# A change to a kernel

A Trainium2 kernel in raw Bass. Each change is traced through the code before it is run; then its result is given, and at the end why.

## The inputs

From the reference program:

~~~python
kernel_name = 'mk_perceiver_d1_seqx_r4_843d24'
~~~

The reference program's inputs, by name, type and shape:

~~~text
x: float32 [32, 64, 256]
ctx_768: float32 [32, 1601, 192]
L0_xattn_Wq: float32 [256, 1024]
L0_xattn_Wkv: float32 [192, 2048]
L0_xattn_Wproj: float32 [1024, 256]
L0_xattn_bproj: float32 [256]
L0_attn_W_in: float32 [1024, 256]
L0_attn_conv_w: float32 [512, 4]
L0_attn_conv_b: float32 [512]
L0_attn_W_xproj: float32 [33, 512]
L0_attn_A_log: float32 [16]
L0_attn_D_param: float32 [512]
L0_attn_W_out: float32 [256, 512]
L0_ffn_gW1: float32 [256, 256]
L0_ffn_gb1: float32 [256]
L0_ffn_gW2: float32 [8, 256]
L0_ffn_gb2: float32 [8]
L0_ffn_eW1: float32 [8, 1024, 256]
L0_ffn_eb1: float32 [8, 1024]
L0_ffn_eW2: float32 [8, 256, 1024]
L0_ffn_eb2: float32 [8, 256]
~~~

## The kernel

This version passes the check below. Parts that the changes do not touch are left out, as marked.

~~~python
from contextlib import ExitStack
import numpy as np
import concourse.bass as bass
from concourse import mybir
F32 = mybir.dt.float32
F16 = mybir.dt.float16
ALU = mybir.AluOpType
ACT = mybir.ActivationFunctionType
AX_X = mybir.AxisListType.X
P = 128
B, T, C = 32, 64, 256
J, CTX = 1601, 192
H, DK = 16, 64
HP = H // 2
PAIR_TOK = 2 * T
NPAIR = B // 2
# ... lines 17 to 20 left out
SCALE = DK ** -0.5
EPS = 1e-5
DI, DS, DC = 512, 16, 4
# ... lines 24 to 30 left out
class LayerNorm:
    def __init__(self, nc, ctx, tag, X, ident, psum, xT, nhalf, xn=None):
        def sb(name, shape):
            return ctx.enter_context(nc.sbuf_tensor(f"{tag}_{name}", shape, F32))
        def sem(name):
            return ctx.enter_context(nc.semaphore(f"{tag}_{name}"))
        self.X, self.ident, self.psum, self.xT, self.nhalf = X, ident, psum, xT, nhalf
        self.stats = sb("stats", [P, NPAIR, 6])
        self.diff = sb("diff", [P, NPAIR])
        self.var = sb("var", [P, NPAIR])
        self.mean = sb("mean", [P, NPAIR])
        self.rstd = sb("rstd", [P, NPAIR])
        self.xn = xn if xn is not None else sb("xn", [P, NPAIR, C])
        self.stats_done = sem("stats_done")
        self.var_done = sem("var_done")
        self.rstd_done = sem("rstd_done")
# ... lines 47 to 49 left out
        self.kept = sem("kept")
    def statistics(self, dve):
        st = self.stats
        with dve.Fori(0, NPAIR // 8) as i:
            for u in range(8):
                n = i * 8 + u
                dve.bn_stats(st[:, bass.ds(n, 1), :].rearrange("p a s -> p (a s)"),
                             self.X[:, bass.ds(n, 1), :].rearrange("p a c -> p (a c)")).then_inc(self.stats_done, 1)
        dve.wait_ge(self.stats_done, NPAIR)
        dve.tensor_tensor(self.diff[:, :], st[:, :, 1], st[:, :, 4], ALU.subtract).then_inc(self.stats_done, 1)
        dve.tensor_tensor(self.mean[:, :], st[:, :, 1], st[:, :, 4], ALU.add).then_inc(self.stats_done, 1)
        dve.tensor_tensor(self.var[:, :], st[:, :, 2], st[:, :, 5], ALU.add).then_inc(self.stats_done, 1)
        dve.wait_ge(self.stats_done, NPAIR + 1)
        dve.scalar_tensor_tensor(self.rstd[:, :], self.diff[:, :], 0.25, self.diff[:, :], ALU.mult,
                                 ALU.mult).then_inc(self.stats_done, 1)
        dve.wait_ge(self.stats_done, NPAIR + 4)
        dve.tensor_scalar(self.mean[:, :], self.mean[:, :], 0.5, None, ALU.mult).then_inc(self.stats_done, 1)
        dve.scalar_tensor_tensor(self.diff[:, :], self.var[:, :], 1.0 / C, self.rstd[:, :], ALU.mult,
                                 ALU.add).then_inc(self.stats_done, 1)
        dve.wait_ge(self.stats_done, NPAIR + 6)
        dve.tensor_scalar(self.var[:, :], self.diff[:, :], EPS, None, ALU.add).then_inc(self.var_done, 1)
    def vector(self, dve):
        self.statistics(dve)
        dve.wait_ge(self.rstd_done, 1)
        for n in range(NPAIR):
            dve.tensor_scalar(self.xn[:, n, :], self.X[:, n, :], self.mean[:, n:n + 1], self.rstd[:, n:n + 1],
                              ALU.subtract, ALU.mult).then_inc(self.normed, 1)
    def gpsimd(self, pool):
        pool.wait_ge(self.var_done, 1)
        pool.tensor_tensor(self.rstd[:, :], self.var[:, :], self.nhalf[:, :], ALU.pow).then_inc(self.rstd_done, 1)
    def turn(self, pe, g):
        pe.wait_ge(self.normed, 2 * g + 2)
        if g >= 4:
            pe.wait_ge(self.kept, g - 3)
# ... lines 84 to 88 left out
    def keep(self, act, g):
        act.wait_ge(self.turned, g + 1)
        act.activation(self.xT[:, :, 2 * g * P:(2 * g + 2) * P].rearrange("p k (n t) -> p k n t", n=2),
                       bank(self.psum, 4 + g % 4).rearrange("p (n k t) -> p k n t", n=2, k=2),
                       ACT.Copy).then_inc(self.kept, 1)
    def tensor(self, pe):
        for g in range(NPAIR // 2):
            self.turn(pe, g)
    def scalar(self, act):
        for g in range(NPAIR // 2):
# ... lines 99 to 101 left out
        half = Q0[:, :, :, :].rearrange("p s b n -> p (s b n)")
# ... lines 103 to 127 left out
def build(nc, a, out):
    with ExitStack() as top:
        def sem(name):
            return top.enter_context(nc.semaphore(name))
        def tensor_in(ctx):
            def sb(name, shape, dt=F32):
                return ctx.enter_context(nc.sbuf_tensor(name, shape, dt))
            return sb
        sb = tensor_in(top)
        psum = top.enter_context(nc.psum_tensor("psum", [P, 8 * 512], F32))
        X = sb("X", [P, NPAIR, C])
        ident = sb("ident", [P, P])
        nhalf = sb("nhalf", [P, NPAIR])
        xT = sb("xT", [P, 2, B * T + 2 * PAIR_TOK])
        XS = nc.dram_tensor("x_rows", (B * T, C), F32, kind="Internal").ap()
        with ExitStack() as mid:
            Q0 = tensor_in(mid)("Q0", [P, 4, 2, H * T], F16)
            ss = StateSpaceWeights(Q0, sem)
            attention(nc, a, sem, tensor_in, psum, X, ident, nhalf, xT, Q0, ss)
            state_space(nc, a, sem, tensor_in, psum, X, ident, nhalf, xT, XS, ss)
        experts(nc, a, out, sem, tensor_in, psum, X, ident, nhalf, xT)
# ... lines 149 to 155 stand in the diff
        qT = sb("qT", [P, HP, 2, PAIR_TOK], F16)
        Q = [Q0, sb("Q1", [P, 4, 2, H * T], F16)]
        yN = [sb(f"yN{i}", [P, JN, 2 * CTX], F16) for i in range(2)]
        yT = [sb(f"yT{i}", [P, 3, J + 1], F16) for i in range(2)]
        JH = 801
        PIECES, RING = 8, 3
        stage = [sb(f"stage{i}", [P, JH]) for i in range(RING)]
        prob = sb("prob", [P, J])
        ph = sb("ph", [P, JN * P], F16)
        pl = sb("pl", [P, JN * P], F16)
        hT = [sb(f"hT{i}", [P, JN, P], F16) for i in range(2)]
        lT = [sb(f"lT{i}", [P, JN, P], F16) for i in range(2)]
        Olo = sb("Olo", [P, CTX])
        Oh = [sb(f"Oh{i}", [P, 3 * P], F16) for i in range(2)]
        OT = sb("OT", [P, HP, 2, 3, P], F16)
        R = [sb(f"R{i}", [P, 2, 4, PAIR_TOK], F16) for i in range(2)]
        mx = sb("mx", [P, 4])
        nb = sb("nb", [P, 2])
        den = sb("den", [P, 4])
        rden = sb("rden", [P, 4])
        bpr = sb("bpr", [P, C])
# ... lines 177 to 188 stand in the diff
        psS = psum[:, 0:2048]
        psP = bank(psum, 4, C)
        psT = bank(psum, 5)
        psO = bank(psum, 6)
        psM = bank(psum, 7)
        wk_flat = WkD[:, :, :, :, :].rearrange("p w g h n -> p w (g h n)")
        CUTS = HP // 2
        def fold_bank(n):
            return bank(psum, 4 + n % 3).rearrange("p (g c) -> p g c", c=C)
# ... lines 198 to 231 left out
        NT = 16 * NPAIR
        BEHIND = 2
        def place(G):
            p, t = divmod(G, 16)
            b, tt = divmod(t, HP)
# ... lines 237 to 241 left out
        def half_cols(part):
            return slice(0, JH) if part % 2 == 0 else slice(JH, J)
        block = ctx.enter_context(nc.Block())
        @block.sync
        def _(sp):
            def load(K):
                be, part = divmod(K, PIECES)
                s, done = stage[K % RING], loaded[K % RING]
# ... lines 250 to 252 left out
                if part < 2:
                    cols = half_cols(part)
                    sp.dma_start(s[:, 0:cols.stop - cols.start], yt[0:P, cols]).then_inc(done, 16)
                elif part < 4:
                    cols = half_cols(part)
                    sp.dma_start(s[0:C1, 0:cols.stop - cols.start], yt[P:CTX, cols]).then_inc(done, 16)
                    sp.dma_start(s[C1:P, 0:cols.stop - cols.start], yt[P:CTX, cols]).then_inc(done, 16)
                elif part < 7:
                    m = 4 * (part - 4)
# ... lines 262 to 274 stand in the diff
            sp.dma_start(Wpr, a["Wproj"].rearrange("(g p) n -> p g n", p=P)).then_inc(wpr_in, 16)
# ... lines 276 to 281 stand in the diff
            def turn_o(G):
                p, t, b, tt = place(G)
                sp.wait_ge(o_kept, G + 1)
                if p:
                    sp.wait_ge(valued, 2 * (p - 1) + tt // 4 + 1)
                sp.dma_start_transpose(OT[:, tt, b, :, :], Oh[G % 2][:, :]).then_inc(o_turned[G % 2], 16)
            for G in range(NT + BEHIND + 1):
# ... lines 289 to 300 left out
                elif G < NT - 4:
                    if G == B * PIECES - PIECES - 2:
                        sp.wait_ge(scored, 2 * 16 * (NPAIR - 1))
# ... lines 304 to 307 left out
        def _(pool):
            def cut(K):
# ... lines 310 to 313 left out
                if be >= 2 and part == 0:
                    pool.wait_ge(scored, 2 * HP * (be - 1))
                if be >= 2 and part == 4:
                    pool.wait_ge(summed, HP * (be - 1))
                pool.wait_ge(loaded[K % RING], loaded_by(K))
                if part < 4:
                    cols = half_cols(part)
                    v = s[:, 0:cols.stop - cols.start]
                    if part < 2:
                        pool.tensor_copy(T_[:, 0, cols], v).then_inc(hi_cut, 1)
                        pool.wait_ge(hi_cut, K + 1)
                        pool.tensor_tensor(T_[:, 2, cols], v, T_[:, 0, cols], ALU.subtract).then_inc(piece_cut, 1)
                    else:
                        pool.tensor_copy(T_[:, 1, cols], v).then_inc(hi_cut, 1)
                        pool.wait_ge(hi_cut, K + 1)
                        pool.tensor_tensor(T_[0:C1, 1, cols], v[0:C1, :], T_[0:C1, 1, cols], ALU.subtract).then_inc(piece_cut, 1)
                else:
                    m, w, r = 4 * (part - 4), (4, 4, 4, 1)[part - 4], JR if part == 7 else P
                    v = s[0:r, 0:w * CTX].rearrange("p (m c) -> p m c", c=CTX)
                    pool.tensor_copy(N_[0:r, m:m + w, 0:CTX], v).then_inc(hi_cut, 1)
# ... lines 334 to 341 stand in the diff
            for G in range(NT):
                p, t = divmod(G, 16)
                if t == 8:
                    if p == 0:
# ... lines 346 to 373 stand in the diff
                    for h2 in range(2):
                        for w in range(2):
                            ins = pe.matmul(ps[:, (2 * c + h2) * P:(2 * c + h2 + 1) * P],
                                            WkD[:, w, g, h2, c * P:(c + 1) * P], qT[:, g, h2, :],
                                            start=(w == 0), stop=(w == 1))
                ins.then_inc(qk_done, 1)
            def score(G):
                p, t, b, tt = place(G)
                if tt == 0:
                    pe.wait_ge(piece_cut, PIECES * (G // HP) + 4)
                if t == 0:
                    pe.wait_ge(qk_lo, HP * (p + 1))
                if G:
                    pe.wait_ge(expd, G)
                for c in range(4):
                    lo, hi = 512 * c, min(J, 512 * (c + 1))
                    for n, (q, y) in enumerate([(0, 0), (1, 1), (0, 2), (2, 0), (3, 1)]):
                        ins = pe.matmul(psS[:, lo:hi], Q[p % 2][:, q, b, tt * P:(tt + 1) * P],
                                        yT[b][:, y, lo:hi], start=(n == 0), stop=(n == 4))
                    if c in (1, 3):
                        ins.then_inc(scored, 1)
            def gather(G):
                b = G // HP % 2
                if G % HP == 0:
                    pe.wait_ge(piece_cut, PIECES * (G // HP + 1))
# ... lines 399 to 409 left out
            def values(n):
                p, half = divmod(n, 2)
                for i in range(2):
                    pe.wait_ge(o_turned[i], 8 * (16 * p + HP + 4 * half + 4))
                for j in range(4):
                    g = 4 * half + j
                    for i, (s, w, part) in enumerate([(0, 0, 0), (2, 0, 0), (0, 1, 0), (1, 0, 1), (1, 1, 1)]):
                        for h2 in range(2):
                            cols = slice(h2 * DK, h2 * DK + DK)
                            ins = pe.matmul(psM[cols, j * P:(j + 1) * P].rearrange("p (b t) -> p b t", b=2),
                                            Wv16[:, w, g, part, cols], OT[:, g, :, s, cols], start=(i == 0), stop=(i == 4))
                ins.then_inc(valued, 1)
            def project(n):
# ... lines 423 to 426 left out
                for j in range(4):
                    for m, (o, w) in enumerate([(0, 0), (0, 1), (1, 0)]):
# ... lines 429 to 431 left out
            def turn_rows(g):
                pe.wait_ge(ln.normed, 2 * g + 2)
                for n in range(2):
                    for k in range(2):
                        ins = pe.transpose(psM[:, (2 * n + k) * P:(2 * n + k + 1) * P], xn[:, n, k * P:(k + 1) * P], ident[:, :])
                ins.then_inc(ln.turned, 1)
            def turn_next(g):
                pe.wait_ge(ln2.normed, 2 * g + 2)
                if g == 0:
                    pe.wait_ge(expd, NT)
                if g >= 4:
                    pe.wait_ge(ln2.kept, g - 3)
# ... lines 444 to 448 left out
                ins.then_inc(ln2.turned, 1)
            def fold(n):
# ... lines 451 to 456 left out
                for j in range(2):
# ... lines 458 to 460 left out
                    else:
                        for s in range(2):
                            pe.matmul(ps[:, j, 0:P], WvS[:, g, s, :], ident[:, :], start=(s == 0), stop=(s == 1))
                        for h2 in range(2):
                            cols = slice(h2 * DK, h2 * DK + DK)
                            for rows in (slice(0, C1), slice(C1, P)):
                                ins = pe.matmul(ps[rows, j, P + h2 * DK:P + h2 * DK + DK], WvS[:, g, 2, cols], ident[:, cols],
                                                start=True, stop=True)
# ... lines 469 to 477 stand in the diff
                if g in (0, 3):
                    pe.wait_ge(q_kept, g // 3 + 1)
                if g >= 4:
                    pe.wait_ge(qk_lo, g - 3)
                qk_group(g, bank(psum, (2 + g) % 4))
            for G in range(NT + BEHIND + 5):
# ... lines 484 to 495 left out
                if t == 4 and p:
                    if p + 1 < NPAIR:
                        pe.wait_ge(qk_lo, HP * (p + 1) + 2)
# ... lines 499 to 501 left out
                if t == 5 and p:
                    project(2 * p - 1)
                if t == 12 and p % 2 == 0 and p + 2 < NPAIR:
                    pe.wait_ge(qk_lo, HP * (p + 2))
                    turn_rows(p // 2 + 1)
                if t == 15 and G < NT:
# ... lines 508 to 514 stand in the diff
                if t in STEPS and p + 1 < NPAIR:
# ... lines 516 to 522 stand in the diff
                        pe.wait_ge(q_kept, 2 * p + 2 + i)
                    else:
                        pe.wait_ge(qk_lo, HP * (p + 1) + i - 2)
                        if t == 5 and p:
                            pe.wait_ge(r_kept, 2 * p)
                    if i < 2:
                        q_half(p + 1, i)
# ... lines 530 to 532 left out
        def _(act):
            def q_copy(n, ps=psM):
                half = n % 2
                act.wait_ge(q_done, n + 1)
                for h2 in range(2):
                    rows = slice(DK * h2, DK * h2 + DK)
                    ins = act.activation(qT[rows, 4 * half:4 * half + 4, h2, :], ps[rows, :].rearrange("p (g t) -> p g t", g=4),
                                         ACT.Copy)
                ins.then_inc(q_hi, 1)
            def qk_high(n, ps=psM):
                p, g = divmod(n, HP)
                act.wait_ge(qk_done, n + 1)
                for c in range(2):
                    ins = act.activation(Q[p % 2][:, c, :, 2 * g * T:(2 * g + 2) * T].rearrange("p b (h t) -> p h b t", h=2),
                                         ps[:, 2 * c * P:(2 * c + 2) * P].rearrange("p (h b t) -> p h b t", h=2, b=2),
                                         ACT.Copy)
# ... lines 549 to 555 left out
            def sum_low(G):
                act.wait_ge(summed, G + 1)
                act.wait_ge(recip, G + 1)
                act.activation(Olo[:, :], psO[:, CTX:2 * CTX], ACT.Copy, scale=rden[:, G % 4:G % 4 + 1]).then_inc(olo_kept, 1)
            def o_high(G):
# ... lines 561 to 563 left out
                act.activation(Oh[G % 2][:, 0:CTX], psT[:, 0:CTX], ACT.Copy).then_inc(o_hi, 1)
            def r_high(n):
                act.wait_ge(valued, n + 1)
                if n >= 2:
                    act.wait_ge(projected, n - 1)
                act.activation(R[n % 2][:, 0, :, :], psM.rearrange("p (g t) -> p g t", g=4), ACT.Copy).then_inc(r_hi, 1)
            def keep_next(g):
                act.wait_ge(ln2.turned, g + 1)
                act.activation(xT[:, :, 2 * g * P:(2 * g + 2) * P].rearrange("p k (n t) -> p k n t", n=2),
# ... lines 573 to 586 stand in the diff
                q_copy(half, bank(psum, half))
            for g in range(HP):
                qk_high(g, bank(psum, (2 + g) % 4))
            for G in range(NT + BEHIND + 5):
                p, t = divmod(G, 16)
                if G < NT:
                    exponentials(G)
# ... lines 594 to 604 left out
                if t == 12 and p % 2 == 0 and p + 2 < NPAIR:
# ... lines 606 to 608 left out
                if t in STEPS and p + 1 < NPAIR:
# ... lines 610 to 612 left out
                    else:
                        qk_high(HP * (p + 1) + i - 2)
        @block.vector
        def _(dve):
            def q_low(n, ps=psM):
                half = n % 2
                dve.wait_ge(q_hi, n + 1)
                for h2 in range(2):
                    rows, other = slice(DK * h2, DK * h2 + DK), slice(DK - DK * h2, P - DK * h2)
                    ins = dve.tensor_tensor(qT[other, 4 * half:4 * half + 4, h2, :], ps[rows, :].rearrange("p (g t) -> p g t", g=4),
                                            qT[rows, 4 * half:4 * half + 4, h2, :], ALU.subtract)
                ins.then_inc(q_kept, 1)
            def qk_low(n, ps=psM):
                p, g = divmod(n, HP)
                dve.wait_ge(qk_hi, n + 1)
                for c in range(2):
                    hi, lo = (Q[p % 2][:, s, :, 2 * g * T:(2 * g + 2) * T].rearrange("p b (h t) -> p h b t", h=2)
                              for s in (c, 2 + c))
                    ins = dve.tensor_tensor(lo, ps[:, 2 * c * P:(2 * c + 2) * P].rearrange("p (h b t) -> p h b t", h=2, b=2),
                                            hi, ALU.subtract)
                ins.then_inc(qk_lo, 1)
            def maximum(G):
                m = 2 * (G % 2)
                for n, (lo, hi) in enumerate([(0, 1024), (1024, J)]):
                    dve.wait_ge(scored, 2 * G + n + 1)
                    dve.tensor_reduce(mx[:, m + n:m + n + 1], psS[:, lo:hi], AX_X, ALU.max).then_inc(maxed, 1)
                dve.wait_ge(maxed, 2 * G + 2)
                dve.tensor_scalar(nb[:, G % 2:G % 2 + 1], mx[:, m:m + 1], mx[:, m + 1:m + 2], -SCALE,
                                  ALU.max, ALU.mult).then_inc(biased, 1)
# ... lines 642 to 649 left out
            def normalise(G):
# ... lines 651 to 653 left out
                dve.scalar_tensor_tensor(psT[:, 0:CTX], psO[:, 0:CTX], rden[:, G % 4:G % 4 + 1], Olo[:, :], ALU.mult,
                                         ALU.add).then_inc(normed, 1)
            def o_low(G):
                o = Oh[G % 2]
                dve.wait_ge(o_hi, G + 1)
                dve.tensor_tensor(o[:, CTX:2 * P], psT[:, P:CTX], o[:, P:CTX], ALU.subtract)
                dve.tensor_tensor(o[:, 2 * P:], psT[:, 0:P], o[:, 0:P], ALU.subtract).then_inc(o_kept, 1)
            def r_low(n):
                dve.wait_ge(r_hi, n + 1)
                dve.tensor_tensor(R[n % 2][:, 1, :, :], psM.rearrange("p (g t) -> p g t", g=4), R[n % 2][:, 0, :, :],
                                  ALU.subtract).then_inc(r_kept, 1)
# ... lines 665 to 689 stand in the diff
                    pair = 2 * g + n
                    dve.tensor_scalar(xn[:, n, :], X[:, pair, :], ln.mean[:, pair:pair + 1], ln.rstd[:, pair:pair + 1],
                                      ALU.subtract, ALU.mult).then_inc(ln.normed, 1)
            def wk_low(g):
                w = slice(512 * g, 512 * g + 512)
                dve.wait_ge(wk_hi, g // 4 + 1)
                dve.tensor_tensor(wk_flat[:, 1, w], Wk32[:, w], wk_flat[:, 0, w], ALU.subtract).then_inc(wk_lo, 1)
            def fold_low(n):
                dve.wait_ge(wvp_hi, n + 1)
                dve.tensor_tensor(folded(1, n), fold_bank(n), folded(0, n), ALU.subtract).then_inc(wvp_kept, 1)
            dve.memset(nhalf[:, :], -0.5).then_inc(half_set, 1)
# ... lines 701 to 710 stand in the diff
            for g in range(HP):
                qk_low(g, bank(psum, (2 + g) % 4))
            for G in range(NT + BEHIND + 5):
                p, t = divmod(G, 16)
                if G < NT:
                    maximum(G)
                    high(G)
# ... lines 718 to 720 left out
                if G == NT + 1:
                    dve.wait_ge(ln2.rstd_done, 1)
# ... lines 723 to 726 left out
                if G == NT + 3:
                    next_rows(range(8, NPAIR - 1))
                if BEHIND <= G < NT + BEHIND:
                    normalise(G - BEHIND)
                if G < 2:
                    for n in range(CUTS * G, CUTS * G + CUTS):
                        fold_low(n)
                if t == 4 and p:
# ... lines 735 to 742 stand in the diff
                        q_low(2 * p + 2 + i)
                    else:
                        qk_low(HP * (p + 1) + i - 2)
                if t == 6 and p:
                    dve.wait_ge(projected, 2 * p)
                    dve.wait_ge(x_biased, p)
                    dve.tensor_tensor(X[:, p - 1, :], psP, X[:, p - 1, :], ALU.add).then_inc(x_added, 1)
# ... lines 750 to 759 stand in the diff
    x_by_step = sem("x_by_step")
    x_stored = sem("x_stored")
    Dp, eA, ss_in = ss.Dp, ss.eA, ss.loaded
    GB = P // DS
    NG = B // GB
    GT = GB * T
# ... lines 766 to 768 left out
    with ExitStack() as ctx:
        sb = tensor_in(ctx)
        xD = sb("xD", [P, KD, B * T])
        zs = sb("zs", [P, KD, B * T])
        Xtm = sb("Xtm", [P, NG * TB, DI], F16)
        ABC = sb("ABC", [P, 3, NG, T])
        sel = sb("sel", [P, 8, P], F16)
        sel_in = sem("sel_in")
        ea_ready = sem("ea_ready")
        with ExitStack() as cs:
# ... lines 779 to 784 left out
            x16 = sbs("x16", [P, KD, TB, 2, 8 * GB], F16)
# ... lines 786 to 802 left out
            def _(sp):
                sp.dma_start(XS.rearrange("(n p) c -> p n c", p=P), X[:, :, :]).then_inc(x_stored, 16)
                by_batch = a["sel"].rearrange("(h t b) s m -> h b t s m", h=2, b=GB)
                for h in range(2):
                    for b in range(GB):
                        lo = 64 * h + 8 * b
                        sp.dma_start(sel[lo:lo + 8, :, :], by_batch[h, b]).then_inc(sel_in, 16)
                sp.wait_ge(x_stored, 16)
                rows = XS.rearrange("(b q j) c -> j b q c", q=T // 4, j=4)
                for j in range(4):
                    sp.dma_start(X[32 * j:32 * j + 32, :, :], rows[j]).then_inc(x_by_step, 16)
            def low(engine, g, tiles):
                engine.wait_ge(x_hi, g + 1)
                for k in tiles:
                    v = x16[:, k, :, :, :].rearrange("p c h (b t) -> p h b c t", b=GB)
                    ins = engine.tensor_tensor(v[:, 1], xs[g % 2][:, k, :].rearrange("p (b c t) -> p b c t", b=GB, c=TB),
                                               v[:, 0], ALU.subtract)
                ins.then_inc(x_lo, 1)
            @block.tensor
            def _(pe):
                def project(g, m):
# ... lines 824 to 829 left out
                    for k in (2, 3, 0, 1):
                        if m == 0 and g >= 2 and k == 0:
                            pe.wait_ge(xd_kept, g - 1)
                        for half in range(2):
                            ins = pe.matmul(bank(psum, 4 * m + k),
                                            Win[:, half, (4 * m + k) * P:(4 * m + k + 1) * P],
                                            xT[:, half, g * GT:(g + 1) * GT], start=(half == 0), stop=(half == 1))
                    ins.then_inc(in_done, 1)
                def turn(g, q):
                    half = bank(psum, 1 + q % 3).bitcast(F16)
# ... lines 840 to 855 left out
                def spread_dbl(first, last):
                    cols = slice(first * T, last * T)
                    for q in range(3):
                        for b in range(GB):
                            lo = (GB - 1 - b) * DS
                            ins = pe.matmul(psum[:, 2048 + q * NG * T + first * T:2048 + q * NG * T + last * T],
                                            spread[:, q, lo:lo + P], xd[:, first:last, b, :], start=(b == 0), stop=(b == GB - 1))
# ... lines 863 to 883 left out
            def _(act):
# ... lines 885 to 887 left out
                def copy_x(g):
# ... lines 889 to 891 left out
                    act.activation(xpad[:, :, :, DC - 1:],
                                   psum[:, 0:2048].rearrange("p (k b t) -> p k b t", k=KD, b=GB),
                                   ACT.Copy).then_inc(x_copied, 1)
                copy_x(0)
                for g in range(NG + 1):
# ... lines 897 to 900 left out
                    if g:
                        for q in range(4):
                            act.wait_ge(x_turned, 4 * (g - 1) + q + 1)
                            act.activation(Xtm[:, (g - 1) * TB + 2 * q:(g - 1) * TB + 2 * q + 2, :].rearrange("p a c -> p (a c)"),
                                           bank(psum, 1 + q % 3).bitcast(F16), ACT.Copy).then_inc(xtm_kept, 1)
                        act.wait_ge(xd_done, g)
                        act.activation(xd[:, g - 1, :, :].rearrange("p b t -> p (b t)"), psum[0:XR, 0:GT],
                                       ACT.Copy).then_inc(xd_kept, 1)
# ... lines 909 to 916 left out
                    if g < NG:
                        act.wait_ge(xs_done, g + 1)
                        for k in range(KD):
                            ins = act.activation(x16[:, k, :, 0, :].rearrange("p c (b t) -> p b c t", b=GB),
                                                 xs[g % 2][:, k, :].rearrange("p (b c t) -> p b c t", b=GB, c=TB), ACT.Copy)
                        ins.then_inc(x_hi, 1)
                        for k in range(KD):
                            act.activation(xD[:, k, g * GT:(g + 1) * GT], xs[g % 2][:, k, :], ACT.Copy, scale=Dp[:, k:k + 1])
                act.wait_ge(abc_done, 1)
                act.activation(ABC[:, :, :, :].rearrange("p q g t -> p (q g t)"), psum[:, 2048:2048 + 3 * NG * T],
                               ACT.Copy)
# ... lines 928 to 933 left out
            def _(dve):
                dve.wait_ge(ss_in, 128)
                for g in range(NG):
# ... lines 937 to 939 left out
                    for k in range(KD):
                        dve.tensor_scalar(xc[:, k, :].rearrange("p (b t) -> p b t", b=GB), xpad[:, k, :, DC - 1:],
                                          cw[:, k, DC - 1:DC], cb[:, k:k + 1], ALU.mult, ALU.add).then_inc(taps, 1)
                    for j in range(DC - 1):
                        if j == 1 and g:
                            low(dve, g - 1, (2, 3))
                        for k in range(KD):
                            dve.wait_ge(taps, 16 * g + 4 * j + k + 1)
                            v = xc[:, k, :].rearrange("p (b t) -> p b t", b=GB)
                            dve.scalar_tensor_tensor(v, xpad[:, k, :, j:j + T], cw[:, k, j:j + 1], v, ALU.mult,
                                                     ALU.add).then_inc(taps, 1)
# ... lines 951 to 955 left out
                    dve.tensor_tensor(xs[g % 2][:, :, :], xc[:, :, :], xs[g % 2][:, :, :], ALU.mult).then_inc(xs_done, 1)
# ... lines 957 to 965 left out
        h2 = [sb(f"h2_{g}", [P, DI]) for g in range(NG)]
# ... lines 967 to 998 left out
        def _(dve):
# ... lines 1000 to 1038 left out
            def own_c(f):
# ... lines 1040 to 1042 left out
                dve.tensor_tensor(lc, ABC[:, 1, :, 4 * f:4 * f + 4][:, :, :, None].to_broadcast([P, NG, 4, GB]),
                                  m8[:, :][:, None, None, :].to_broadcast([P, NG, 4, GB]), ALU.mult).then_inc(lc_done, 1)
            def gate(f):
                z = zs[:, :, :].rearrange("p k (g b t) -> p (k g) t b", g=NG, t=T)[:, :, 4 * f:4 * f + 4, :]
                dve.wait_ge(y_turned, f + 1)
                dve.tensor_tensor(z, psT.rearrange("p (k t b) -> p k t b", t=4, b=GB), z, ALU.mult).then_inc(gated, 1)
            def add(p):
# ... lines 1050 to 1052 left out
                dve.tensor_tensor(X[:, p, :], psW(p), X[:, p, :], ALU.add).then_inc(x2_added, 1)
            own_c(0)
            own_c(1)
            for t in range(T):
                f = t // 4
                for g in range(NG):
                    dve.wait_ge(u_done, NG * t + g + 1)
                    dve.wait_ge(h1_done, NG * t + g + 1)
                    dve.scalar_tensor_tensor(h2[g][:, :], psU[g], Bb[:, g, t:t + 1], h1[g][:, :], ALU.mult,
                                             ALU.add).then_inc(h2_done, 1)
# ... lines 1063 to 1072 left out
        def _(act):
# ... lines 1074 to 1079 left out
            def copy_sums(f):
# ... lines 1081 to 1083 left out
                act.activation(ysb[f % 2][:, :], psY[f % 2], ACT.Copy).then_inc(ysb_kept, 1)
# ... lines 1085 to 1093 left out
        def _(pool):
# ... lines 1095 to 1098 left out
            def through(i, g):
# ... lines 1100 to 1103 left out
                pool.tensor_tensor(o, z, x, ALU.add).then_inc(y_ready, 1)
# ... lines 1105 to 1166 left out
def experts(nc, a, out, sem, tensor_in, psum, X, ident, nhalf, xT):
    NQ = T // 4
    with ExitStack() as ctx:
        sb = tensor_in(ctx)
# ... lines 1171 to 1218 left out
        def cut(pool, st, j):
# ... lines 1220 to 1223 left out
            hi, lo = (v[st % 2][:, 4 * j:4 * j + 4, :].rearrange("p (k u) n -> p k (u n)", k=2) for v in (whi, wlo))
            pool.tensor_copy(hi, wrow).then_inc(hi_cut, 1)
            pool.wait_ge(hi_cut, n + 1)
            pool.tensor_tensor(lo, wrow, hi, ALU.subtract).then_inc(lo_cut, 1)
# ... lines 1228 to 1235 left out
        def keep_rows(act, st, j):
# ... lines 1237 to 1240 left out
            act.activation(wrow, psW.rearrange("p (k n) -> p k n", k=2), ACT.Copy).then_inc(row_kept, 1)
        with ExitStack() as cs:
# ... lines 1243 to 1255 left out
            ln = LayerNorm(nc, cs, "ln3", X, ident, psum, xT, nhalf, xn)
            block = cs.enter_context(nc.Block())
            @block.sync
            def _(sp):
# ... lines 1260 to 1267 left out
                for q in range(3):
                    sp.dma_start(eb1r[32 * q:32 * q + 32, :], a["eb1"][:, None, :].to_broadcast([E, 4, DFF])).then_inc(w_small, 16)
                    sp.dma_start(eb2r[32 * q:32 * q + 32, :], a["eb2"][:, None, :].to_broadcast([E, 4, C])).then_inc(w_small, 16)
# ... lines 1271 to 1284 left out
            def _(dve):
                ln.vector(dve)
                dve.wait_ge(w_small, 16 * 13)
                dve.tensor_reduce(first[:, :], ident[:, :].rearrange("p (g a) -> p a g", a=4), AX_X, ALU.add).then_inc(eb_done, 1)
# ... lines 1289 to 1291 left out
                dve.tensor_tensor(eb1s[64:96, :], eb1r[64:96, :], eb1s[64:96, :], ALU.subtract).then_inc(eb_done, 1)
                dve.tensor_tensor(eb2s[64:96, :], eb2r[64:96, :], eb2s[64:96, :], ALU.subtract).then_inc(eb_done, 1)
                for n in range(8):
                    c, m = divmod(n, 2)
                    dve.wait_ge(gate_relu, n + 1)
                    dve.tensor_reduce(hs[:, m, 16 * c:16 * c + 16], Hr[n % 4].rearrange("p (t b) -> p t b", b=B), AX_X,
                                      ALU.add).then_inc(gate_sum, 1)
                dve.wait_ge(g_mm, 1)
                dve.tensor_scalar(g32[:, :], psum[:, 1024:1024 + T], 1.0 / B, gb2[:, 0:1], ALU.mult,
                                  ALU.add).then_inc(g_step, 1)
# ... lines 1302 to 1304 left out
                dve.tensor_tensor(glo[:, :], g32[:, :], ghi[:, :], ALU.subtract).then_inc(g_step, 1)
                dve.wait_ge(g_step, 3)
                for g, cut in enumerate((ghi, glo)):
                    dve.tensor_tensor(Gbd[g][:, :, :], cut[:, :][:, :, None].to_broadcast([P, T, 4]),
                                      first[:, :][:, None, :].to_broadcast([P, T, 4]), ALU.mult).then_inc(g_step, 1)
            @block.tensor
            def _(pe):
                for g in range(4):
                    ln.turn(pe, g)
                for c in range(4):
                    pe.wait_ge(ln.kept, 2 * c + 2)
# ... lines 1316 to 1370 left out
        def mixed_out(st, u):
            s, cols = st % 4, slice(16 * u, 16 * u + 16)
# ... lines 1373 to 1378 left out
        def _(sp):
# ... lines 1380 to 1383 left out
            for q in range(0, NQ, 4):
                sp.wait_ge(added, 8 * (FT - 1) + q // 2 + 2)
                for j in range(4):
                    sp.dma_start(to[j][:, q:q + 4, :], X[32 * j:32 * j + 32, q:q + 4, :]).then_inc(stored, 16)
# ... lines 1388 to 1481 left out
        def _(act):
            def keep_mixed(st, v):
                act.wait_ge(mixed, 4 * st + v + 1)
                act.activation(mixed_out(st, 2 * v), mixed_in(0), ACT.Copy).then_inc(kept_even, 1)
            def keep_pre(ob, G):
# ... lines 1487 to 1489 left out
                act.activation(hpre[G % 2][:, :], apply_bank(G), ACT.Copy).then_inc(hpre_kept, 1)
# ... lines 1491 to 1510 left out
        def _(dve):
# ... lines 1512 to 1514 left out
            def add(ob, Q):
# ... lines 1516 to 1519 left out
                dve.tensor_tensor(x, apply_bank(4 + Q), x, ALU.add).then_inc(added, 1)
            def gate_rows(q):
                rows = slice(32 * q, 32 * q + 32)
                dve.tensor_scalar(Gexp[rows, :, :], (ghi, glo, ghi)[q][rows, :][:, :, None].to_broadcast([32, T, B]),
                                  first[rows, 0:1], None, ALU.mult).then_inc(g_rows, 1)
# ... lines 1525 to 1535 left out
def kernel(**inputs):
# ... lines 1537 to 1542 left out
    WkS = np.zeros((2, DK, HP, 2, 2 * P), np.float32)
    WvS = np.zeros((2, DK, HP, 3, P), np.float32)
    for h2 in range(2):
# ... lines 1546 to 1584 left out
~~~

## The check

Each version is built for the chip and then run in the instruction-level simulator with its race detector on. The run must end, and the outputs must be finite and agree with the reference within bounds. A version can fail by a data race, a semaphore race, a deadlock, NaN or inf, wrong values, a read of memory that it has not written, or a refusal by the build. The simulator fills memory that was never written with NaN and refuses most reads of bytes that still belong to an earlier tile. The race detector takes semaphore waits and drains, with what follows from them, as order. Queue order serves between TensorE's matmuls and transposes, except in the row-tile case below; on another engine it does not order a compute instruction's write after an earlier compute instruction's read, whatever the distance. It also counts as data races, when nothing orders them, two engines on one PSUM bank and 32-partition quadrant, reads included; two matmuls from different row tiles of one tiling mode into one bank and quadrant; and two Pool instructions in which different Q7 cores both read or both write the same 16 partitions, the cores being counted from each operand's start partition. A wait on an engine's compute instruction covers its earlier compute instructions. Most reads of SBUF or PSUM bytes last written under another tensor's name are refused, padding included.

## Change 1, to the kernel above

~~~diff
--- before.py
+++ after.py
@@ -149,7 +149,8 @@
 def attention(nc, a, sem, tensor_in, psum, X, ident, nhalf, xT, Q0, ss):
     with ExitStack() as ctx:
         sb = tensor_in(ctx)
-        Wq = sb("Wq", [P, 2, H * DK])
+        Wq16 = sb("Wq16", [P, 2, 2, H * DK], F16)
+        xh = sb("xh", [P, 2, 2, 2 * PAIR_TOK], F16)
         WkD = sb("WkD", [P, 2, HP, 2, 2 * P], F16)
         Wv16 = sb("Wv16", [P, 2, HP, 2, P], F16)
         Wp16 = sb("Wp16", [P, 2, HP, C], F16)
@@ -177,12 +178,14 @@
         Wk32 = Q[1][:, :, :, :].rearrange("p s b n -> p (s b n)").bitcast(F32)
         WvS = Wk32[:, 0:HP * 3 * P].rearrange("p (g s n) -> p g s n", g=HP, s=3)
         Wpr = yN[1][:, :, :].rearrange("p n c -> p (n c)")[:, 0:2 * HP * C].bitcast(F32).rearrange("p (g c) -> p g c", g=HP)
+        Wq32 = OT[:, :, :, :, :].rearrange("p g b s n -> p (g b s n)").bitcast(F32)[:, 0:2 * H * DK].rearrange("p (k n) -> p k n", k=2)
         xn = xT[:, :, B * T:]
         ln = LayerNorm(nc, ctx, "ln1", X, ident, psum, xT, nhalf, xn)
         ln2 = LayerNorm(nc, ctx, "ln2", X, ident, psum, xT, nhalf, xn)
         XN2 = [v.bitcast(F32)[:, 0:9 * C].rearrange("p (n c) -> p n c", c=C)
                for v in (yN[0][:, :, :].rearrange("p n c -> p (n c)"), yT[0][:, :, :].rearrange("p s j -> p (s j)"))]
-        x_in, w_in, wk_in, bias_in = sem("x_in"), sem("w_in"), sem("wk_in"), sem("bias_in")
+        x_in, x_rest, w_in, wk_in, bias_in = sem("x_in"), sem("x_rest"), sem("w_in"), sem("wk_in"), sem("bias_in")
+        wq_hi, wq_lo, rows_hi, rows_kept = sem("wq_hi"), sem("wq_lo"), sem("rows_hi"), sem("rows_kept")
         half_set, wk_hi, wk_lo, x_biased = sem("half_set"), sem("wk_hi"), sem("wk_lo"), sem("x_biased")
         wpr_in, wvs_in = sem("wpr_in"), sem("wvs_in")
         wvp_done, wvp_hi, wvp_kept = sem("wvp_done"), sem("wvp_hi"), sem("wvp_kept")
@@ -262,13 +265,15 @@
                     sp.dma_start(s[:, 0:4 * CTX].rearrange("p (m c) -> p m c", c=CTX), yn[:, m:m + 4, :]).then_inc(done, 16)
                 else:
                     sp.dma_start(s[0:JR, 0:CTX], a["ctxR"][be]).then_inc(done, 16)
-            sp.dma_start(X[:, :, :], a["x"].rearrange("(n p) c -> p n c", p=P)).then_inc(x_in, 16)
+            rows = a["x"].rearrange("(n p) c -> p n c", p=P)
+            sp.dma_start(X[:, 0:2, :], rows[:, 0:2, :]).then_inc(x_in, 16)
+            sp.dma_start(Wq32, a["Wq"].rearrange("(k p) n -> p k n", p=P)).then_inc(w_in, 16)
             sp.dma_start(ident[:, :], a["ident"]).then_inc(x_in, 16)
             Wk4 = Wk32.rearrange("p (g h n) -> p g h n", g=HP, h=2)
-            for h2 in range(2):
-                for rows in (slice(0, DK), slice(DK, P)):
-                    sp.dma_start(Wk4[rows, :, h2, :], a["WkS"][h2 * DK:(h2 + 1) * DK, :, h2, :]).then_inc(wk_in, 16)
-            sp.dma_start(Wq[:, :, :], a["Wq"].rearrange("(k p) n -> p k n", p=P)).then_inc(w_in, 16)
+            for g in (0, 4):
+                for h2 in range(2):
+                    for half in (slice(0, DK), slice(DK, P)):
+                        sp.dma_start(Wk4[half, g:g + 4, h2, :], a["WkS"][h2 * DK:(h2 + 1) * DK, g:g + 4, h2, :]).then_inc(wk_in, 16)
             for K in range(RING):
                 load(K)
             sp.dma_start(bpr[:, :], a["bproj"].partition_broadcast(P)).then_inc(bias_in, 16)
@@ -276,6 +281,7 @@
             load(RING)
             sp.wait_ge(wk_lo, HP)
             sp.dma_start(WvS, a["WvS"]).then_inc(wvs_in, 16)
+            sp.dma_start(X[:, 2:, :], rows[:, 2:, :]).then_inc(x_rest, 16)
             for K in range(RING + 1, PIECES + 2):
                 load(K)
             sp.wait_ge(pad_set, 2)
@@ -334,8 +340,10 @@
                     pool.wait_ge(hi_cut, K + 1)
                     pool.tensor_tensor(N_[0:r, m:m + w, CTX:], v, N_[0:r, m:m + w, 0:CTX], ALU.subtract).then_inc(piece_cut, 1)
             pool.wait_ge(half_set, 1)
-            ln.gpsimd(pool)
-            pool.wait_ge(wk_lo, HP)
+            def factor(norm, n, cols):
+                pool.wait_ge(norm.var_done, n)
+                pool.tensor_tensor(norm.rstd[:, cols], norm.var[:, cols], nhalf[:, cols], ALU.pow).then_inc(norm.rstd_done, 1)
+            factor(ln, 1, slice(0, 2))
             for K in range(PIECES):
                 cut(K)
             cut(PIECES)
@@ -346,28 +354,26 @@
                         pool.wait_ge(bias_in, 16)
                     pool.wait_ge(ln.normed, 2 * (p // 2) + 2)
                     pool.tensor_tensor(X[:, p, :], X[:, p, :], bpr[:, :], ALU.add).then_inc(x_biased, 1)
+                if G == 6:
+                    factor(ln, 2, slice(2, NPAIR))
                 if G == NT - 6:
-                    pool.wait_ge(ln2.var_done, 1)
-                    pool.tensor_tensor(ln2.rstd[:, 0:NPAIR - 1], ln2.var[:, 0:NPAIR - 1], nhalf[:, 0:NPAIR - 1],
-                                       ALU.pow).then_inc(ln2.rstd_done, 1)
+                    factor(ln2, 1, slice(0, NPAIR - 1))
                 pool.wait_ge(hi_kept, G + 1)
                 if G:
                     pool.wait_ge(lo_turned, 16 * G)
                 pool.tensor_tensor(pl[:, 0:J], prob[:, :], ph[:, 0:J], ALU.subtract).then_inc(lo_kept, 1)
                 if G + PIECES + 1 < B * PIECES:
                     cut(G + PIECES + 1)
-            pool.wait_ge(ln2.var_done, 2)
-            pool.tensor_tensor(ln2.rstd[:, NPAIR - 1:], ln2.var[:, NPAIR - 1:], nhalf[:, NPAIR - 1:],
-                               ALU.pow).then_inc(ln2.rstd_done, 1)
+            factor(ln2, 2, slice(NPAIR - 1, NPAIR))
         @block.tensor
         def _(pe):
             def q_half(pair, half, ps=psM):
                 for g in range(4):
-                    for k in range(2):
+                    for n, (w, x, k) in enumerate([(0, 0, 0), (0, 0, 1), (0, 1, 0), (0, 1, 1), (1, 0, 0), (1, 0, 1)]):
                         ins = pe.matmul(ps[:, g * P:(g + 1) * P],
-                                        Wq[:, k, (4 * half + g) * P:(4 * half + g + 1) * P],
-                                        xT[:, k, pair * PAIR_TOK:(pair + 1) * PAIR_TOK],
-                                        start=(k == 0), stop=(k == 1))
+                                        Wq16[:, w, k, (4 * half + g) * P:(4 * half + g + 1) * P],
+                                        xh[:, x, k, pair % 2 * PAIR_TOK:(pair % 2 + 1) * PAIR_TOK],
+                                        start=(n == 0), stop=(n == 5))
                 ins.then_inc(q_done, 1)
             def qk_group(g, ps=psM):
                 for c in range(2):
@@ -469,9 +475,9 @@
                 ins.then_inc(wvp_done, 1)
             pe.wait_ge(x_in, 32)
             turn_rows(0)
-            pe.wait_ge(ln.kept, 1)
-            pe.wait_ge(w_in, 16)
+            pe.wait_ge(rows_kept, 1)
             for half in range(2):
+                pe.wait_ge(wq_lo, half + 1)
                 q_half(0, half, bank(psum, half))
             for g in range(HP):
                 pe.wait_ge(wk_lo, g + 1)
@@ -508,7 +514,7 @@
                     if p + 1 < NPAIR:
                         pe.wait_ge(qk_lo, HP * (p + 2))
                         if p % 2 == 0 and p + 2 < NPAIR:
-                            pe.wait_ge(ln.kept, p // 2 + 2)
+                            pe.wait_ge(rows_kept, p // 2 + 2)
                     else:
                         pe.wait_ge(r_kept, 2 * p)
                     values(2 * p)
@@ -516,7 +522,7 @@
                     i = STEPS.index(t)
                     if i == 0:
                         pe.wait_ge(qk_lo, HP * (p + 1))
-                        pe.wait_ge(ln.kept, (p + 1) // 2 + 1)
+                        pe.wait_ge(rows_kept, (p + 1) // 2 + 1)
                         if p:
                             pe.wait_ge(r_kept, 2 * p - 1)
                     elif i < 3:
@@ -573,14 +579,18 @@
                                bank(psum, g % 4).rearrange("p (n k t) -> p k n t", n=2, k=2), ACT.Copy).then_inc(ln2.kept, 1)
             def keep_rows(g):
                 act.wait_ge(ln.turned, g + 1)
-                act.activation(xT[:, :, 2 * g * P:(2 * g + 2) * P].rearrange("p k (n t) -> p k n t", n=2),
-                               psM.rearrange("p (n k t) -> p k n t", n=2, k=2), ACT.Copy).then_inc(ln.kept, 1)
+                act.activation(xh[:, 0, :, :].rearrange("p k (n t) -> p k n t", n=2),
+                               psM.rearrange("p (n k t) -> p k n t", n=2, k=2), ACT.Copy).then_inc(rows_hi, 1)
             def fold_high(n):
                 act.wait_ge(wvp_done, n + 1)
                 act.activation(folded(0, n), fold_bank(n), ACT.Copy).then_inc(wvp_hi, 1)
-            act.wait_ge(wk_in, 64)
+            act.wait_ge(w_in, 16)
+            for half in range(2):
+                w = slice(512 * half, 512 * half + 512)
+                act.activation(Wq16[:, 0, :, w], Wq32[:, :, w], ACT.Copy).then_inc(wq_hi, 1)
             for half in range(2):
                 w = slice(2048 * half, 2048 * half + 2048)
+                act.wait_ge(wk_in, 64 * half + 64)
                 act.activation(wk_flat[:, 0, w], Wk32[:, w], ACT.Copy).then_inc(wk_hi, 1)
             keep_rows(0)
             for half in range(2):
@@ -665,25 +675,37 @@
             def next_stats(pair):
                 dve.wait_ge(x_added, pair + 1)
                 dve.bn_stats(ln2.stats[:, pair, :], X[:, pair, :]).then_inc(ln2.stats_done, 1)
-            def next_factors(cols, done):
-                st = ln2.stats
-                diff, var, mean, rstd = (v[:, cols] for v in (ln2.diff, ln2.var, ln2.mean, ln2.rstd))
-                dve.wait_ge(ln2.stats_done, done)
-                dve.tensor_tensor(diff, st[:, cols, 1], st[:, cols, 4], ALU.subtract).then_inc(ln2.stats_done, 1)
-                dve.tensor_tensor(mean, st[:, cols, 1], st[:, cols, 4], ALU.add).then_inc(ln2.stats_done, 1)
-                dve.tensor_tensor(var, st[:, cols, 2], st[:, cols, 5], ALU.add).then_inc(ln2.stats_done, 1)
-                dve.wait_ge(ln2.stats_done, done + 1)
-                dve.scalar_tensor_tensor(rstd, diff, 0.25, diff, ALU.mult, ALU.mult).then_inc(ln2.stats_done, 1)
-                dve.wait_ge(ln2.stats_done, done + 4)
-                dve.tensor_scalar(mean, mean, 0.5, None, ALU.mult).then_inc(ln2.stats_done, 1)
-                dve.scalar_tensor_tensor(diff, var, 1.0 / C, rstd, ALU.mult, ALU.add).then_inc(ln2.stats_done, 1)
-                dve.wait_ge(ln2.stats_done, done + 6)
-                dve.tensor_scalar(var, diff, EPS, None, ALU.add).then_inc(ln2.var_done, 1)
+            def factors(norm, cols, done):
+                st = norm.stats
+                diff, var, mean, rstd = (v[:, cols] for v in (norm.diff, norm.var, norm.mean, norm.rstd))
+                dve.wait_ge(norm.stats_done, done)
+                dve.tensor_tensor(diff, st[:, cols, 1], st[:, cols, 4], ALU.subtract).then_inc(norm.stats_done, 1)
+                dve.tensor_tensor(mean, st[:, cols, 1], st[:, cols, 4], ALU.add).then_inc(norm.stats_done, 1)
+                dve.tensor_tensor(var, st[:, cols, 2], st[:, cols, 5], ALU.add).then_inc(norm.stats_done, 1)
+                dve.wait_ge(norm.stats_done, done + 1)
+                dve.scalar_tensor_tensor(rstd, diff, 0.25, diff, ALU.mult, ALU.mult).then_inc(norm.stats_done, 1)
+                dve.wait_ge(norm.stats_done, done + 4)
+                dve.tensor_scalar(mean, mean, 0.5, None, ALU.mult).then_inc(norm.stats_done, 1)
+                dve.scalar_tensor_tensor(diff, var, 1.0 / C, rstd, ALU.mult, ALU.add).then_inc(norm.stats_done, 1)
+                dve.wait_ge(norm.stats_done, done + 6)
+                dve.tensor_scalar(var, diff, EPS, None, ALU.add).then_inc(norm.var_done, 1)
             def next_rows(pairs):
                 for pair in pairs:
                     dve.tensor_scalar(XN2[pair // 9][:, pair % 9, :], X[:, pair, :], ln2.mean[:, pair:pair + 1],
                                       ln2.rstd[:, pair:pair + 1], ALU.subtract, ALU.mult).then_inc(ln2.normed, 1)
+            def row_stats(pairs):
+                for pair in pairs:
+                    dve.bn_stats(ln.stats[:, pair, :], X[:, pair, :]).then_inc(ln.stats_done, 1)
+            def rows_low(g):
+                dve.wait_ge(rows_hi, g + 1)
+                hi, lo = (xh[:, h, :, :].rearrange("p k (n t) -> p k n t", n=2) for h in range(2))
+                dve.tensor_tensor(lo, psM.rearrange("p (n k t) -> p k n t", n=2, k=2), hi, ALU.subtract).then_inc(rows_kept, 1)
+            def wq_low(half):
+                w = slice(512 * half, 512 * half + 512)
+                dve.wait_ge(wq_hi, half + 1)
+                dve.tensor_tensor(Wq16[:, 1, :, w], Wq32[:, :, w], Wq16[:, 0, :, w], ALU.subtract).then_inc(wq_lo, 1)
             def normal_rows(g):
+                dve.wait_ge(ln.rstd_done, 2 if g else 1)
                 if g:
                     dve.wait_ge(ln.turned, g)
                 for n in range(2):
@@ -701,10 +723,15 @@
             dve.memset(ph[:, J:], 0.0).then_inc(pad_set, 1)
             dve.memset(pl[:, J:], 0.0).then_inc(pad_set, 1)
             dve.wait_ge(x_in, 32)
-            ln.statistics(dve)
-            dve.wait_ge(ln.rstd_done, 1)
+            row_stats(range(2))
+            factors(ln, slice(0, 2), 2)
+            wq_low(0)
             normal_rows(0)
-            for g in range(HP):
+            wq_low(1)
+            for g in range(4):
+                wk_low(g)
+            rows_low(0)
+            for g in range(4, HP):
                 wk_low(g)
             q_low(0, bank(psum, 0))
             q_low(1, bank(psum, 1))
@@ -735,8 +762,16 @@
                     r_low(2 * p - 1)
                 if t == 11 and p % 2 == 0 and p + 2 < NPAIR:
                     normal_rows(p // 2 + 1)
+                if t == 12 and p % 2 == 0 and p + 2 < NPAIR:
+                    rows_low(p // 2 + 1)
                 if t == 15 and G < NT:
                     r_low(2 * p)
+                if 2 <= G < 6:
+                    if G == 2:
+                        dve.wait_ge(x_rest, 16)
+                    row_stats(range(4 * G - 6, min(4 * G - 2, NPAIR)))
+                    if G == 5:
+                        factors(ln, slice(2, NPAIR), NPAIR + 6)
                 if t in STEPS and p + 1 < NPAIR:
                     i = STEPS.index(t)
                     if i < 2:
@@ -750,10 +785,10 @@
                 if t == 7 and 0 < p < NPAIR:
                     next_stats(p - 1)
                 if G == NT - 8:
-                    next_factors(slice(0, NPAIR - 1), NPAIR - 1)
+                    factors(ln2, slice(0, NPAIR - 1), NPAIR - 1)
                 if G == NT + 6:
                     next_stats(NPAIR - 1)
-                    next_factors(slice(NPAIR - 1, NPAIR), NPAIR + 6)
+                    factors(ln2, slice(NPAIR - 1, NPAIR), NPAIR + 6)
                     dve.wait_ge(ln2.rstd_done, 2)
                     next_rows(range(NPAIR - 1, NPAIR))
 def state_space(nc, a, sem, tensor_in, psum, X, ident, nhalf, xT, XS, ss):
~~~

### Trace

**Step 1. Hunks in order.**
- `Wq` (8192 B per partition) goes; `Wq16` (2·2·1024·2 = 8192 B) and `xh` (2·2·256·2 = 2048 B) come.
- `Wq32` is a view of `OT`; new semaphores are `x_rest`, `wq_hi`, `wq_lo`, `rows_hi` and `rows_kept`.
- SP: X is loaded in two parts, Wq goes to `Wq32`, and WkS is cut into eight DMAs on `wk_in`. `X[:, 2:]` follows `wk_lo`.
- Pool: `factor` replaces `ln.gpsimd` and the ln2 code; `pool.wait_ge(wk_lo, HP)` goes.
- PE: `q_half` runs six fp16 matmuls per group; waits move to `rows_kept` and `wq_lo`.
- ACT: Wq high halves are added, Wk is cast after `64 * half + 64`, and `keep_rows` writes `xh`.
- DVE: `factors`, `row_stats`, `rows_low` and `wq_low` are added, and their calls are placed.

**Step 2. Space and views.** Growth is 2048 B net; the total cannot be formed from the printed lines. `OT` has 8·2·3·128 = 6144 fp16, or 3072 fp32; `Wq32` takes 2048 of them. It is written and read under the name `OT`. Does `turn_o(0)` overwrite it early? It waits `o_kept` 1, raised by DVE after both `wq_low` calls, and these waited for `wq_hi` 1 and 2 from ACT. Both readers are finished by then.

**Step 3. X and ident loads.** `x_in` gets 16 from `X[:, 0:2, :]` and 16 from ident. DVE and PE wait for 32, the whole sum, so either order of landing is safe. `w_in` has one DMA and a wait of 16. `x_rest` has one DMA and a wait of 16 at G == 2. The name `rows` is no longer rebound on SP before its second use, since the inner loop variable is now `half`.

**Step 4. The WkS loads.** The producer is
`for g in (0, 4): for h2 in range(2): for half in (...): sp.dma_start(Wk4[half, g:g + 4, h2, :], ...).then_inc(wk_in, 16)`.
Trips 1 to 4 load g 0..3; trips 5 to 8 load g 4..7. The sum is 8·16 = 128. No wait stands between trip 4 and trip 5, so all eight may be in flight on one semaphore.

The consumer on ACT is `act.wait_ge(wk_in, 64 * half + 64)`: 64 for half 0, 128 for half 1. After 64 it reads `Wk32[:, 0:2048]`, which is g 0..3 (512 columns per g), all four first DMAs.

Can 64 be reached without those four? Each DMA posts 16 separate increments. The Trainium skill's DMA page says completion is not FIFO per issuing engine, and that two DMAs in flight on one semaphore let a later one's early increments fill the count of an earlier one. Trip 5 could supply some of the 64 while trip 4 has not landed. On HWDGE a DMA on k < 16 engines also has its remaining 16 − k written at once. So the wait at 64 can be met by different sets of increments.

Is there another order? ACT has earlier waited only for `w_in` 16, which says nothing about trips 1 to 4. DVE reaches `Wk32` through `wk_hi`, which inherits the same wait. Nothing closes this. The former code had four DMAs and a wait for 64, the full count; the new count of 64 is a partial one. The wait at 128 is full and sound.

**Step 5. First statistics.** `row_stats(range(2))` gives `stats_done` 2; `factors(..., 2)` adds six, making 8. The fourteen later pairs come at G = 2 (2..5), G = 3 (6..9), G = 4 (10..13) and G = 5 (14, 15). That reaches 22 = NPAIR + 6, the argument of the second call. `var_done` goes 1 then 2, and Pool's `factor` waits for 1 and 2. `normal_rows(1)` runs at G = 11 and waits for `rstd_done` 2, which Pool raises at its G = 6. The counts agree.

**Step 6. Removed Pool wait.** `pool.wait_ge(wk_lo, HP)` preceded cuts 0 to 8. These cuts write the buffers of batch elements 0 and 1 from `stage`; pieces 0..7 go to element 0 and piece 8 is part 0 of element 1. `Wk32` lives in `Q[1]`, so the cuts do not touch it. The left-out lines of `cut` hold its buffer choice.

**Step 7. The prologue as a cycle.** DVE runs `wq_low(0)`, `normal_rows(0)`, `wq_low(1)`, `wk_low` 0..3, `rows_low(0)`. ACT runs both Wq halves, both Wk halves, then `keep_rows(0)`. PE turns rows on `ln.normed` 2 and then waits `rows_kept` 1. ACT waits only on DMAs before `keep_rows(0)`, so `rows_hi` 1 arrives and no cycle forms.

**Step 8. `xh` reuse.** `keep_rows(p // 2 + 1)` overwrites `xh` at t == 12 of an even p. It waits for `ln.turned`, and PE's `turn_rows` there follows `qk_lo` HP·(p+2), hence every `q_half` of pair p+1. The read of the old rows is over. `rows_low` waits `rows_hi`, so ACT and DVE take bank 7 in turn. `values(2p)` waits `rows_kept` p//2 + 2 before it writes `psM`. For p = 0 that is 2; for p = 12 it is 8. Both are delivered.

**Step 9. DVE at t == 12.** Could `rows_low` wait for a `qk_low` that DVE issues later in the same trip? PE's `turn_rows` wait precedes its own `STEPS` block, so a `STEPS` entry at 12 or later would already block PE on itself; the list's line is left out. Nothing printed shows a cycle.

**Step 10. Values and operands.** Three products of high and low fp16 parts drop only low by low. Each group of six has `start=(n == 0)`, `stop=(n == 5)` and is contiguous in issue order. The DVE subtractions take one PSUM input, and Pool's operands are in SBUF. No numerical fault shows.

**Step 11. Weighing.** The certain structural fault is step 4: `act.wait_ge(wk_in, 64)` is a partial count over eight unordered DMAs on one semaphore. It depends on no runtime timing to be ambiguous, so the race detector should name it as a semaphore race, ahead of the data race on `Wk32` that it implies. The remaining places closed, apart from left-out lines. The forecast is a semaphore race at `wk_in`, with some doubt whether the detector counts DMAs of one queue as ordered.

Verdict before the run: it fails with a semaphore race (chance of passing: 17 in 100).

### Result

The version failed with a semaphore race.

~~~text
SemaphoreRace: Activation (I-21436) waits for semaphore $118 wk_in >= 64, which can be met by SP (I-55) (incremented it to 16), SP (I-56) (incremented it to 32), SP (I-57) (incremented it to 48), SP (I-58) (incremented it to 64) and also by SP (I-59) (incremented it to 80), SP (I-60) (incremented it to 96), SP (I-61) (incremented it to 112), SP (I-62) (incremented it to 128): on hardware the wait may pass after either.
~~~

## Trying a fix

Step 4 found this fault. The message's I-55 to I-58 are its trips 1 to 4 and I-59 to I-62 its trips 5 to 8; the Activation wait is half 0's 64. Each group of four DMAs needs its own semaphore, awaited in full; this keeps the early start.

~~~diff
--- before.py
+++ after.py
@@ -186,4 +186,5 @@
                for v in (yN[0][:, :, :].rearrange("p n c -> p (n c)"), yT[0][:, :, :].rearrange("p s j -> p (s j)"))]
         x_in, x_rest, w_in, wk_in, bias_in = sem("x_in"), sem("x_rest"), sem("w_in"), sem("wk_in"), sem("bias_in")
+        wk_rest = sem("wk_rest")
         wq_hi, wq_lo, rows_hi, rows_kept = sem("wq_hi"), sem("wq_lo"), sem("rows_hi"), sem("rows_kept")
         half_set, wk_hi, wk_lo, x_biased = sem("half_set"), sem("wk_hi"), sem("wk_lo"), sem("x_biased")
@@ -274,5 +275,5 @@
                 for h2 in range(2):
                     for half in (slice(0, DK), slice(DK, P)):
-                        sp.dma_start(Wk4[half, g:g + 4, h2, :], a["WkS"][h2 * DK:(h2 + 1) * DK, g:g + 4, h2, :]).then_inc(wk_in, 16)
+                        sp.dma_start(Wk4[half, g:g + 4, h2, :], a["WkS"][h2 * DK:(h2 + 1) * DK, g:g + 4, h2, :]).then_inc((wk_in, wk_rest)[g // 4], 16)
             for K in range(RING):
                 load(K)
@@ -591,5 +592,5 @@
             for half in range(2):
                 w = slice(2048 * half, 2048 * half + 2048)
-                act.wait_ge(wk_in, 64 * half + 64)
+                act.wait_ge((wk_in, wk_rest)[half], 64)
                 act.activation(wk_flat[:, 0, w], Wk32[:, w], ACT.Copy).then_inc(wk_hi, 1)
             keep_rows(0)
~~~

Trips 1 to 4 now raise only `wk_in` and trips 5 to 8 only `wk_rest`, so each wait for 64 counts every increment of its semaphore. DVE inherits both through `wk_hi`. SBUF use is unchanged and one semaphore is added. The run stopped early in the program, so a later fault may have been hidden, likely around `xh`, the moved statistics or a left-out line. The printed counts of those parts agree, which makes a pass likely. Chance of passing: 80 in 100.

The patched version passed the check.

The pass confirms that, with `wk_rest` for trips 5 to 8, both waits for 64 are sound for the simulator; the patched version was not run on a chip. The patch cures the fault: each wait is now the full sum of its group. It gives up none of the change's overlap, since the first cast still need not wait for the last four loads, and costs one semaphore. No second fault showed.

## Why change 1 failed

The rule is that a wait on a semaphore shared by DMAs in flight together, with no wait between them, shows that data has landed only when it asks for their full sum. It comes from the Trainium skill's DMA page. Before the change, four loads and one wait for all 64 protected the cast.

On a chip. ACT could cast `Wk32[:, 0:2048]` while part of it has not landed, giving wrong key weights; no version was run on one.

The trace in hindsight. Step 4 decided it, and it holds.

Step 10's "The DVE subtractions take one PSUM input" is true of `rows_low` but not of `wq_low`, whose inputs `Wq32` and `Wq16` are both in SBUF; nothing turns on it. Other counts hold on recount: `stats_done` 2 + 6 + 14 = 22 = NPAIR + 6, `rows_kept` reaches 8 for p = 12, and `Wq32` takes 2048 of 3072 fp32.

Step 11's doubt, "whether the detector counts DMAs of one queue as ordered", is settled for this wait: their place in one queue did not make it safe. The patched version differs only in the semaphore of the last four WkS loads and its wait, so its pass bears out steps 2, 3 and 5 to 10 for the simulator, apart from that sentence of step 10. That includes what step 6 left to the left-out lines of `cut` and step 9 to the left-out `STEPS`.

To carry over. When a load is split into more DMAs on one semaphore and a consumer now waits for part of the sum, check that a wait stands between the groups or that each group has its own semaphore awaited at its full count.
